# Interleaved row groups with a resident residual, a finer transpose ring, and paired output stores

A Trainium2 kernel in raw Bass, reviewed for correctness before it was run.

## The reference

~~~python
import numpy as np
import jax
import jax.numpy as jnp
def _softmax(x, axis=-1):
    return jax.nn.softmax(x, axis=axis)
def _gelu(x):
    return jax.nn.gelu(x, approximate=True)
def _silu(x):
    return jax.nn.silu(x)
def _sigmoid(x):
    return jax.nn.sigmoid(x)
def _layernorm(x, axis=-1, eps=1e-05):
    m = jnp.mean(x, axis=axis, keepdims=True)
    v = jnp.var(x, axis=axis, keepdims=True)
    return (x - m) / jnp.sqrt(v + eps)
def _scatter_add(tgt, idx, src, axis=0):
    return tgt.at[idx].add(src)
def _segment_sum(src, seg, n):
    return jax.ops.segment_sum(src, seg, n)
kernel_name = 'mk_adj_resnorm_d1_adj_r2_e74a3f'
def setup_inputs(seed: int=0):
    np.random.seed(seed)
    _w = jnp.asarray
    def _rec_inputs():
        import jax
        import jax.numpy as jnp
        _gk = jax.random.key(seed)
        x = -0.000929 + 1 * jax.random.normal(jax.random.fold_in(_gk, 1), (8192, 64), jnp.float32)
        _w = (1.0 + jnp.arange(8192, dtype=jnp.float32)) ** (-0.5)
        _w = _w / _w.mean()
        _pij = jnp.clip(0.000488281 * _w[:, None] * _w[None, :], 0.0, 1.0)
        _a = jax.random.uniform(jax.random.fold_in(_gk, 2), (8192, 8192)) < _pij
        _a = jnp.logical_or(_a, jnp.eye(8192, dtype=bool))
        _af = _a.astype(jnp.float32)
        _af = _af * jax.random.uniform(jax.random.fold_in(_gk, 3), (8192, 8192), jnp.float32, 0.05, 1)
        adj = _af
        return (x, adj)
    x, adj = _rec_inputs()
    def _L0_gnn_setup():
        import jax, jax.numpy as jnp
        import numpy as np
        P_DROP = 0.1
        key = jax.random.key(seed)
        k1, k2, k3 = jax.random.split(key, 3)
        N, D = (8192, 64)
        x = jax.random.normal(k1, (N, D), dtype=jnp.float32)
        adj = jax.random.uniform(k2, (N, N), dtype=jnp.float32)
        u = jax.random.uniform(k3, (N, D), dtype=jnp.float32)
        return {'x': x, 'adj': adj, 'u': u}
    _L0_gnn_all = _L0_gnn_setup()
    _L0_gnn_in = {k: v for k, v in _L0_gnn_all.items() if k in ('u',)}
    del _L0_gnn_all
    return {'x': x, 'adj': adj, 'L0_gnn_u': _L0_gnn_in['u']}
def reference(x, adj, L0_gnn_u):
    import jax
    import jax.numpy as jnp
    def _L0_gnn_ref(x, adj, u):
        import jax, jax.numpy as jnp
        import numpy as np
        P_DROP = 0.1
        keep = (u >= P_DROP).astype(x.dtype)
        x_drop = x * keep / (1.0 - P_DROP)
        return jnp.matmul(adj, x_drop)
    x = _layernorm(x + _L0_gnn_ref(x, adj, L0_gnn_u), axis=-1)
    return x
_drawn_inputs = setup_inputs
def setup_inputs(seed=0):
    import zlib
    import numpy as np
    out = dict(_drawn_inputs(seed))
    spreads = {}
    factors = {}
    for name, (base, spread) in spreads.items():
        noise = np.random.default_rng([zlib.crc32(name.encode()), seed]).standard_normal(out[name].shape)
        drawn = base * np.exp(spread * noise) if base else spread * noise
        out[name] = jnp.asarray(drawn.astype(out[name].dtype))
    for name, factor in factors.items():
        out[name] = (out[name] * factor).astype(out[name].dtype)
    return out
~~~

## The kernel before

This version passed the check below.

~~~python
from contextlib import ExitStack
import concourse.bass as bass
from concourse import mybir
F32 = mybir.dt.float32
ALU = mybir.AluOpType
P = 128
Q = 4
B = 32
P_DROP = 0.1
EPS = 1e-5
def build(nc, x, adj, u, out):
    N, D = x.shape
    ROWS = 512
    G = N // ROWS
    KQ = N // Q
    KC = 512
    C = KQ // KC
    J = KC // B
    TH = ROWS // B // 2
    UNITS = 2 * C
    RING = 4
    W = ROWS // P
    LOADED = 16 * Q
    assert G % 2 == 0 and UNITS % RING == 0 and C % 2 == 0 and 2 * D == P
    adj_v = adj.rearrange("(g t r) (q k) -> g q r t k", g=G, r=B, q=Q)
    x_v = x.rearrange("(q k s) d -> q s k d", q=Q, s=B)
    u_v = u.rearrange("(q k s) d -> q s k d", q=Q, s=B)
    x_rows = x.rearrange("(g p w) d -> g p (w d)", g=G, w=W)
    out_rows = out.rearrange("(g p w) d -> g p (w d)", g=G, w=W)
    with ExitStack() as ctx:
        def sb(name, shape):
            return ctx.enter_context(nc.sbuf_tensor(name, shape, F32))
        def psum(name, shape):
            return ctx.enter_context(nc.psum_tensor(name, shape, F32))
        def sem(name):
            return ctx.enter_context(nc.semaphore(name))
        adj_in = sb("adj_in", [P, RING, TH * KC])
        adj_t = sb("adj_t", [P, 2, J * ROWS])
        x_drop = sb("x_drop", [P, C * J, D])
        u_sb = sb("u_sb", [P, C * J, D])
        fold = sb("fold", [P, D])
        sums = sb("sums", [P, ROWS])
        x_res = sb("x_res", [P, 2, W * D])
        h = sb("h", [P, 2, W * D])
        stats = sb("stats", [P, W, 6])
        mean_var = sb("mean_var", [P, 2, W, 2])
        var_eps = sb("var_eps", [P, 2, W])
        neg_half = sb("neg_half", [P, W])
        rstd = sb("rstd", [P, W])
        y = sb("y", [P, 2, W * D])
        acc = [psum(f"acc{i}", [P, 512]) for i in range(2)]
        agg = psum("agg", [P, 512])
        adj_loaded = [sem(f"adj_loaded{i}") for i in range(RING)]
        x_loaded = sem("x_loaded")
        x_dropped = sem("x_dropped")
        unit_turned = sem("unit_turned")
        chunk_used = sem("chunk_used")
        sums_copied = sem("sums_copied")
        agg_ready = sem("agg_ready")
        res_loaded = [sem(f"res_loaded{i}") for i in range(2)]
        h_ready = sem("h_ready")
        stats_ready = sem("stats_ready")
        stats_aggregated = sem("stats_aggregated")
        var_ready = sem("var_ready")
        rstd_ready = sem("rstd_ready")
        centred = sem("centred")
        h_free = sem("h_free")
        out_stored = [sem(f"out_stored{i}") for i in range(2)]
        fold_step = sem("fold_step")
        const_ready = sem("const_ready")
        def load_units(eng, quads, g, units, first):
            for n in units:
                if not first or n >= RING:
                    eng.wait_ge(unit_turned, g * UNITS + n - RING + 1)
                c, half = n // 2, n % 2
                for q in quads:
                    dst = adj_in[q * B:(q + 1) * B, n % RING, :].rearrange("p (t k) -> p t k", t=TH)
                    src = adj_v[g, q, :, half * TH:(half + 1) * TH, c * KC:(c + 1) * KC]
                    eng.dma_start(dst, src).then_inc(adj_loaded[n % RING], 16)
        def load_stream(eng, quads):
            load_units(eng, quads, 0, range(2), True)
            for q in quads:
                eng.dma_start(x_drop[q * B:(q + 1) * B, :, :], x_v[q]).then_inc(x_loaded, 16)
                eng.dma_start(u_sb[q * B:(q + 1) * B, :, :], u_v[q]).then_inc(x_loaded, 16)
            load_units(eng, quads, 0, range(2, UNITS), True)
            with eng.Fori(1, G) as g:
                load_units(eng, quads, g, range(UNITS), False)
        block = ctx.enter_context(nc.Block())
        @block.sync
        def _(sp):
            load_stream(sp, (0, 1))
        @block.scalar
        def _(act):
            load_stream(act, (2, 3))
        @block.vector
        def _(dve):
            def turn_units(g, units, first):
                for n in units:
                    c, half = n // 2, n % 2
                    dve.wait_ge(adj_loaded[n % RING], (g * (UNITS // RING) + n // RING + 1) * LOADED)
                    if half == 0 and (not first or c >= 2):
                        dve.wait_ge(chunk_used, g * C + c - 1)
                    src = adj_in[:, n % RING, :].rearrange("p (t j r) -> p t j r", t=TH, j=J)
                    dst = adj_t[:, c % 2, :].rearrange("p (j t r) -> p t j r", j=J, r=B)
                    nc.vector.transpose(dst[:, half * TH:(half + 1) * TH], src).then_inc(unit_turned, 1)
            def copy_sums(g, b):
                dve.wait_ge(chunk_used, (g + 1) * C)
                nc.vector.tensor_copy(sums[:, :], acc[b][:, :]).then_inc(sums_copied, 1)
            def add_residual(g, b):
                dve.wait_ge(agg_ready, g + 1)
                dve.wait_ge(res_loaded[b], (g - b) * 8 + 16)
                dve.wait_ge(h_free, g + 1)
                nc.vector.scalar_tensor_tensor(out=h[:, b, :], in0=agg[:, 0:W * D], scalar=1.0 / (1.0 - P_DROP),
                                               in1=x_res[:, b, :], op0=ALU.mult, op1=ALU.add).then_inc(h_ready, 1)
            def row_stats(b):
                for w in range(W):
                    nc.vector.bn_stats(out=stats[:, w, :], in_=h[:, b, w * D:(w + 1) * D]).then_inc(stats_ready, 1)
            def aggregate_stats(b):
                for w in range(W):
                    nc.vector.bn_aggr(out=mean_var[:, b, w, :], in_=stats[:, w, :]).then_inc(stats_aggregated, 1)
            def add_eps(b):
                nc.vector.tensor_scalar(var_eps[:, b, :], mean_var[:, b, :, 1], EPS, None, ALU.add).then_inc(var_ready, 1)
            def group(g, b):
                turn_units(g, range(0, 2), False)
                copy_sums(g - 1, 1 - b)
                turn_units(g, range(2, 4), False)
                add_residual(g - 1, 1 - b)
                dve.wait_ge(h_ready, g)
                turn_units(g, range(4, 5), False)
                row_stats(1 - b)
                dve.wait_ge(stats_ready, g * W)
                turn_units(g, range(5, 6), False)
                aggregate_stats(1 - b)
                dve.wait_ge(stats_aggregated, g * W)
                turn_units(g, range(6, 7), False)
                add_eps(1 - b)
                turn_units(g, range(7, UNITS), False)
            turn_units(0, range(2), True)
            dve.wait_ge(x_loaded, 2 * Q * 16)
            for c in range(C):
                steps = slice(c * J, (c + 1) * J)
                nc.vector.scalar_tensor_tensor(out=x_drop[:, steps, :], in0=u_sb[:, steps, :], scalar=P_DROP,
                                               in1=x_drop[:, steps, :], op0=ALU.is_ge,
                                               op1=ALU.mult).then_inc(x_dropped, 1)
            turn_units(0, range(2, UNITS), True)
            group(1, 1)
            with dve.Fori(1, G // 2) as pair:
                group(2 * pair, 0)
                group(2 * pair + 1, 1)
            copy_sums(G - 1, 1)
            add_residual(G - 1, 1)
            dve.wait_ge(h_ready, G)
            row_stats(1)
            dve.wait_ge(stats_ready, G * W)
            aggregate_stats(1)
            dve.wait_ge(stats_aggregated, G * W)
            add_eps(1)
        @block.tensor
        def _(pe):
            def contract(g, b, chunks, first=False, bank_used=True):
                for c in chunks:
                    pe.wait_ge(unit_turned, g * UNITS + 2 * c + 2)
                    if first:
                        pe.wait_ge(x_dropped, c + 1)
                    if c == 0 and bank_used:
                        pe.wait_ge(sums_copied, g - 1)
                    for j in range(J):
                        half = j % 2
                        last = nc.tensor.matmul(acc[b][half * D:(half + 1) * D, :], x_drop[:, c * J + j, :],
                                                adj_t[:, c % 2, j * ROWS:(j + 1) * ROWS],
                                                start=(c == 0 and j < 2), stop=(c == C - 1 and j >= J - 2))
                    last.then_inc(chunk_used, 1)
            def fold_halves(g):
                pe.wait_ge(sums_copied, g + 1)
                for w in range(W):
                    last = nc.tensor.matmul(agg[:, w * D:(w + 1) * D],
                                            sums[:, :].rearrange("k (p w) -> k w p", w=W)[:, w, :], fold[:, :],
                                            start=True, stop=True)
                last.then_inc(agg_ready, 1)
            def group(g, b):
                contract(g, b, range(0, 1))
                fold_halves(g - 1)
                contract(g, b, range(1, C))
            contract(0, 0, range(C), first=True, bank_used=False)
            contract(1, 1, range(0, 1), bank_used=False)
            pe.wait_ge(const_ready, 1)
            fold_halves(0)
            contract(1, 1, range(1, C))
            with pe.Fori(1, G // 2) as pair:
                group(2 * pair, 0)
                group(2 * pair + 1, 1)
            fold_halves(G - 1)
        @block.gpsimd
        def _(pool):
            def load_residual(g, b, first):
                if not first:
                    pool.wait_ge(h_ready, g - 1)
                pool.dma_start(x_res[:, b, :], x_rows[g]).then_inc(res_loaded[b], 16)
            def normalise(g, b, first):
                pool.wait_ge(var_ready, g + 1)
                nc.gpsimd.tensor_tensor(rstd[:, :], var_eps[:, b, :], neg_half[:, :], ALU.pow).then_inc(rstd_ready, 1)
                if not first:
                    pool.wait_ge(out_stored[b], (g - b) * 8)
                y_rows = y[:, b, :].rearrange("p (w d) -> p w d", w=W)
                nc.gpsimd.tensor_tensor(y_rows, h[:, b, :].rearrange("p (w d) -> p w d", w=W),
                                        mean_var[:, b, :, 0:1].broadcast_to([P, W, D]),
                                        ALU.subtract).then_inc(centred, 1)
                pool.wait_ge(rstd_ready, g + 1)
                pool.wait_ge(centred, g + 1)
                last = nc.gpsimd.tensor_tensor(y_rows, y_rows, rstd[:, :].rearrange("p (w d) -> p w d", d=1).broadcast_to([P, W, D]),
                                               ALU.mult)
                last.then_inc(h_free, 1)
                pool.wait_ge(h_free, g + 3)
                pool.dma_start(out_rows[g], y[:, b, :]).then_inc(out_stored[b], 16)
            pool.sem_inc(h_free, 2)
            load_residual(0, 0, True)
            load_residual(1, 1, True)
            nc.gpsimd.memset(fold[:, :], 0.0).then_inc(fold_step, 1)
            nc.gpsimd.memset(neg_half[:, :], -0.5).then_inc(fold_step, 1)
            pool.wait_ge(fold_step, 2)
            nc.gpsimd.affine_select(out=fold[:, :], in_=fold[:, :], compare_op=ALU.not_equal, fill=1.0, base=0,
                                    pattern=[[-1, D]], channel_multiplier=1).then_inc(fold_step, 1)
            pool.wait_ge(fold_step, 3)
            nc.gpsimd.affine_select(out=fold[:, :], in_=fold[:, :], compare_op=ALU.not_equal, fill=1.0, base=-D,
                                    pattern=[[-1, D]], channel_multiplier=1).then_inc(const_ready, 1)
            for b in range(2):
                normalise(b, b, True)
                load_residual(b + 2, b, False)
            with pool.Fori(1, G // 2 - 1) as pair:
                for b in range(2):
                    normalise(2 * pair + b, b, False)
                    load_residual(2 * pair + b + 2, b, False)
            for b in range(2):
                normalise(G - 2 + b, b, False)
            for b in range(2):
                pool.wait_ge(out_stored[b], G // 2 * 16)
def kernel(x, adj, L0_gnn_u):
    import numpy as np
    import concourse.bacc as bacc
    from concourse.bass_utils import run_bass_kernel_spmd
    nc = bacc.Bacc("TRN2", target_bir_lowering=False, num_devices=1)
    arrays, args = {}, []
    for name, a in (("x", x), ("adj", adj), ("u", L0_gnn_u)):
        a = np.ascontiguousarray(a)
        arrays[name] = a
        args.append(nc.dram_tensor(name, a.shape, mybir.dt.from_np(a.dtype), kind="ExternalInput").ap())
    out = nc.dram_tensor("out", x.shape, F32, kind="ExternalOutput").ap()
    build(nc, *args, out)
    r = run_bass_kernel_spmd(nc, [arrays], core_ids=[0])
    return r.results[0]["out"]
~~~

## The change

The change regroups the adjacency rows so that each group of 512 takes 128 rows from each quarter of the matrix. The group's residual rows are then already in SBUF in the layout used for the matmul, so `x` is loaded once and serves both dropout and the residual add. Neighbouring rows share a partition (`E = 2`), which makes `x`, `u` and output runs 512 bytes long. The input ring becomes eight smaller units, and the output of two groups is stored together.

~~~diff
--- before.py
+++ after.py
@@ -9,39 +9,40 @@
 P_DROP = 0.1
 EPS = 1e-5
 def build(nc, x, adj, u, out):
     N, D = x.shape
-    ROWS = 512
-    G = N // ROWS
+    G = 16
+    ROWS = N // G
+    RP = ROWS // Q
+    TB = RP // B
     KQ = N // Q
     KC = 512
     C = KQ // KC
     J = KC // B
-    TH = ROWS // B // 2
-    UNITS = 2 * C
-    RING = 4
+    E = 2
+    UNITS = C * Q
+    RING = 8
     W = ROWS // P
     LOADED = 16 * Q
-    assert G % 2 == 0 and UNITS % RING == 0 and C % 2 == 0 and 2 * D == P
-    adj_v = adj.rearrange("(g t r) (q k) -> g q r t k", g=G, r=B, q=Q)
-    x_v = x.rearrange("(q k s) d -> q s k d", q=Q, s=B)
-    u_v = u.rearrange("(q k s) d -> q s k d", q=Q, s=B)
-    x_rows = x.rearrange("(g p w) d -> g p (w d)", g=G, w=W)
-    out_rows = out.rearrange("(g p w) d -> g p (w d)", g=G, w=W)
+    assert ROWS == 512 and G % 2 == 0 and UNITS % RING == 0 and C % 2 == 0 and 2 * D == P and W == TB
+    adj_v = adj.rearrange("(a g t r) (q k) -> g a q r t k", a=Q, t=TB, r=B, q=Q)
+    x_v = x.rearrange("(q k s e) d -> q s k (e d)", q=Q, s=B, e=E)
+    u_v = u.rearrange("(q k s e) d -> q s k (e d)", q=Q, s=B, e=E)
+    out_v = out.rearrange("(q k s e) d -> q s k (e d)", q=Q, s=B, e=E)
+    STEPS = C * J
     with ExitStack() as ctx:
         def sb(name, shape):
             return ctx.enter_context(nc.sbuf_tensor(name, shape, F32))
         def psum(name, shape):
             return ctx.enter_context(nc.psum_tensor(name, shape, F32))
         def sem(name):
             return ctx.enter_context(nc.semaphore(name))
-        adj_in = sb("adj_in", [P, RING, TH * KC])
+        adj_in = sb("adj_in", [P, RING, TB * KC])
         adj_t = sb("adj_t", [P, 2, J * ROWS])
-        x_drop = sb("x_drop", [P, C * J, D])
-        u_sb = sb("u_sb", [P, C * J, D])
+        x_sb = sb("x_sb", [P, STEPS * D])
+        x_drop = sb("x_drop", [P, STEPS * D])
         fold = sb("fold", [P, D])
         sums = sb("sums", [P, ROWS])
-        x_res = sb("x_res", [P, 2, W * D])
         h = sb("h", [P, 2, W * D])
         stats = sb("stats", [P, W, 6])
         mean_var = sb("mean_var", [P, 2, W, 2])
         var_eps = sb("var_eps", [P, 2, W])
@@ -56,36 +57,35 @@
         unit_turned = sem("unit_turned")
         chunk_used = sem("chunk_used")
         sums_copied = sem("sums_copied")
         agg_ready = sem("agg_ready")
-        res_loaded = [sem(f"res_loaded{i}") for i in range(2)]
         h_ready = sem("h_ready")
         stats_ready = sem("stats_ready")
         stats_aggregated = sem("stats_aggregated")
         var_ready = sem("var_ready")
         rstd_ready = sem("rstd_ready")
         centred = sem("centred")
         h_free = sem("h_free")
-        out_stored = [sem(f"out_stored{i}") for i in range(2)]
+        out_stored = sem("out_stored")
         fold_step = sem("fold_step")
         const_ready = sem("const_ready")
-        def load_units(eng, quads, g, units, first):
+        def load_units(eng, quads, g, units, ring_used):
             for n in units:
-                if not first or n >= RING:
+                if ring_used or n >= RING:
                     eng.wait_ge(unit_turned, g * UNITS + n - RING + 1)
-                c, half = n // 2, n % 2
+                c, a = n // Q, n % Q
                 for q in quads:
-                    dst = adj_in[q * B:(q + 1) * B, n % RING, :].rearrange("p (t k) -> p t k", t=TH)
-                    src = adj_v[g, q, :, half * TH:(half + 1) * TH, c * KC:(c + 1) * KC]
+                    dst = adj_in[q * B:(q + 1) * B, n % RING, :].rearrange("p (t k) -> p t k", t=TB)
+                    src = adj_v[g, a, q, :, :, c * KC:(c + 1) * KC]
                     eng.dma_start(dst, src).then_inc(adj_loaded[n % RING], 16)
         def load_stream(eng, quads):
-            load_units(eng, quads, 0, range(2), True)
             for q in quads:
-                eng.dma_start(x_drop[q * B:(q + 1) * B, :, :], x_v[q]).then_inc(x_loaded, 16)
-                eng.dma_start(u_sb[q * B:(q + 1) * B, :, :], u_v[q]).then_inc(x_loaded, 16)
-            load_units(eng, quads, 0, range(2, UNITS), True)
+                part = slice(q * B, (q + 1) * B)
+                eng.dma_start(x_sb[part, :].rearrange("p (k f) -> p k f", f=E * D), x_v[q]).then_inc(x_loaded, 16)
+                eng.dma_start(x_drop[part, :].rearrange("p (k f) -> p k f", f=E * D), u_v[q]).then_inc(x_loaded, 16)
+            load_units(eng, quads, 0, range(UNITS), False)
             with eng.Fori(1, G) as g:
-                load_units(eng, quads, g, range(UNITS), False)
+                load_units(eng, quads, g, range(UNITS), True)
         block = ctx.enter_context(nc.Block())
         @block.sync
         def _(sp):
             load_stream(sp, (0, 1))
@@ -93,26 +93,28 @@
         def _(act):
             load_stream(act, (2, 3))
         @block.vector
         def _(dve):
-            def turn_units(g, units, first):
+            def turn_units(g, units, buffers_used=True):
                 for n in units:
-                    c, half = n // 2, n % 2
+                    c, a = n // Q, n % Q
                     dve.wait_ge(adj_loaded[n % RING], (g * (UNITS // RING) + n // RING + 1) * LOADED)
-                    if half == 0 and (not first or c >= 2):
+                    if a == 0 and (buffers_used or c >= 2):
                         dve.wait_ge(chunk_used, g * C + c - 1)
-                    src = adj_in[:, n % RING, :].rearrange("p (t j r) -> p t j r", t=TH, j=J)
-                    dst = adj_t[:, c % 2, :].rearrange("p (j t r) -> p t j r", j=J, r=B)
-                    nc.vector.transpose(dst[:, half * TH:(half + 1) * TH], src).then_inc(unit_turned, 1)
+                    src = adj_in[:, n % RING, :].rearrange("p (t k s e) -> p e t k s", t=TB, s=B, e=E)
+                    dst = adj_t[:, c % 2, :].rearrange("p (k e a t r) -> p a e t k r", e=E, a=Q, t=TB, r=B)[:, a]
+                    for e in range(E):
+                        last = nc.vector.transpose(dst[:, e], src[:, e])
+                    last.then_inc(unit_turned, 1)
             def copy_sums(g, b):
                 dve.wait_ge(chunk_used, (g + 1) * C)
                 nc.vector.tensor_copy(sums[:, :], acc[b][:, :]).then_inc(sums_copied, 1)
             def add_residual(g, b):
                 dve.wait_ge(agg_ready, g + 1)
-                dve.wait_ge(res_loaded[b], (g - b) * 8 + 16)
                 dve.wait_ge(h_free, g + 1)
                 nc.vector.scalar_tensor_tensor(out=h[:, b, :], in0=agg[:, 0:W * D], scalar=1.0 / (1.0 - P_DROP),
-                                               in1=x_res[:, b, :], op0=ALU.mult, op1=ALU.add).then_inc(h_ready, 1)
+                                               in1=x_sb[:, bass.ds(g * (W * D), W * D)], op0=ALU.mult,
+                                               op1=ALU.add).then_inc(h_ready, 1)
             def row_stats(b):
                 for w in range(W):
                     nc.vector.bn_stats(out=stats[:, w, :], in_=h[:, b, w * D:(w + 1) * D]).then_inc(stats_ready, 1)
             def aggregate_stats(b):
@@ -120,30 +122,28 @@
                     nc.vector.bn_aggr(out=mean_var[:, b, w, :], in_=stats[:, w, :]).then_inc(stats_aggregated, 1)
             def add_eps(b):
                 nc.vector.tensor_scalar(var_eps[:, b, :], mean_var[:, b, :, 1], EPS, None, ALU.add).then_inc(var_ready, 1)
             def group(g, b):
-                turn_units(g, range(0, 2), False)
+                turn_units(g, range(0, 4))
                 copy_sums(g - 1, 1 - b)
-                turn_units(g, range(2, 4), False)
+                turn_units(g, range(4, 8))
                 add_residual(g - 1, 1 - b)
                 dve.wait_ge(h_ready, g)
-                turn_units(g, range(4, 5), False)
+                turn_units(g, range(8, 9))
                 row_stats(1 - b)
                 dve.wait_ge(stats_ready, g * W)
-                turn_units(g, range(5, 6), False)
+                turn_units(g, range(9, 10))
                 aggregate_stats(1 - b)
                 dve.wait_ge(stats_aggregated, g * W)
-                turn_units(g, range(6, 7), False)
+                turn_units(g, range(10, 11))
                 add_eps(1 - b)
-                turn_units(g, range(7, UNITS), False)
-            turn_units(0, range(2), True)
+                turn_units(g, range(11, UNITS))
             dve.wait_ge(x_loaded, 2 * Q * 16)
             for c in range(C):
-                steps = slice(c * J, (c + 1) * J)
-                nc.vector.scalar_tensor_tensor(out=x_drop[:, steps, :], in0=u_sb[:, steps, :], scalar=P_DROP,
-                                               in1=x_drop[:, steps, :], op0=ALU.is_ge,
-                                               op1=ALU.mult).then_inc(x_dropped, 1)
-            turn_units(0, range(2, UNITS), True)
+                steps = slice(c * J * D, (c + 1) * J * D)
+                nc.vector.scalar_tensor_tensor(out=x_drop[:, steps], in0=x_drop[:, steps], scalar=P_DROP,
+                                               in1=x_sb[:, steps], op0=ALU.is_ge, op1=ALU.mult).then_inc(x_dropped, 1)
+            turn_units(0, range(UNITS), buffers_used=False)
             group(1, 1)
             with dve.Fori(1, G // 2) as pair:
                 group(2 * pair, 0)
                 group(2 * pair + 1, 1)
@@ -158,24 +158,25 @@
         @block.tensor
         def _(pe):
             def contract(g, b, chunks, first=False, bank_used=True):
                 for c in chunks:
-                    pe.wait_ge(unit_turned, g * UNITS + 2 * c + 2)
+                    pe.wait_ge(unit_turned, g * UNITS + (c + 1) * Q)
                     if first:
                         pe.wait_ge(x_dropped, c + 1)
                     if c == 0 and bank_used:
                         pe.wait_ge(sums_copied, g - 1)
                     for j in range(J):
                         half = j % 2
-                        last = nc.tensor.matmul(acc[b][half * D:(half + 1) * D, :], x_drop[:, c * J + j, :],
+                        i = c * J + j
+                        last = nc.tensor.matmul(acc[b][half * D:(half + 1) * D, :], x_drop[:, i * D:(i + 1) * D],
                                                 adj_t[:, c % 2, j * ROWS:(j + 1) * ROWS],
                                                 start=(c == 0 and j < 2), stop=(c == C - 1 and j >= J - 2))
                     last.then_inc(chunk_used, 1)
             def fold_halves(g):
                 pe.wait_ge(sums_copied, g + 1)
+                of_w = sums[:, :].rearrange("f (q k s e) -> f k e q s", q=Q, s=B, e=E)
                 for w in range(W):
-                    last = nc.tensor.matmul(agg[:, w * D:(w + 1) * D],
-                                            sums[:, :].rearrange("k (p w) -> k w p", w=W)[:, w, :], fold[:, :],
+                    last = nc.tensor.matmul(agg[:, w * D:(w + 1) * D], of_w[:, w // E, w % E], fold[:, :],
                                             start=True, stop=True)
                 last.then_inc(agg_ready, 1)
             def group(g, b):
                 contract(g, b, range(0, 1))
@@ -191,31 +192,27 @@
                 group(2 * pair + 1, 1)
             fold_halves(G - 1)
         @block.gpsimd
         def _(pool):
-            def load_residual(g, b, first):
-                if not first:
-                    pool.wait_ge(h_ready, g - 1)
-                pool.dma_start(x_res[:, b, :], x_rows[g]).then_inc(res_loaded[b], 16)
-            def normalise(g, b, first):
+            def normalise(g, b):
                 pool.wait_ge(var_ready, g + 1)
                 nc.gpsimd.tensor_tensor(rstd[:, :], var_eps[:, b, :], neg_half[:, :], ALU.pow).then_inc(rstd_ready, 1)
-                if not first:
-                    pool.wait_ge(out_stored[b], (g - b) * 8)
-                y_rows = y[:, b, :].rearrange("p (w d) -> p w d", w=W)
-                nc.gpsimd.tensor_tensor(y_rows, h[:, b, :].rearrange("p (w d) -> p w d", w=W),
-                                        mean_var[:, b, :, 0:1].broadcast_to([P, W, D]),
+                h_rows = h[:, b, :].rearrange("p (w d) -> p w d", w=W)
+                nc.gpsimd.tensor_tensor(h_rows, h_rows, mean_var[:, b, :, 0:1].broadcast_to([P, W, D]),
                                         ALU.subtract).then_inc(centred, 1)
                 pool.wait_ge(rstd_ready, g + 1)
                 pool.wait_ge(centred, g + 1)
-                last = nc.gpsimd.tensor_tensor(y_rows, y_rows, rstd[:, :].rearrange("p (w d) -> p w d", d=1).broadcast_to([P, W, D]),
-                                               ALU.mult)
-                last.then_inc(h_free, 1)
-                pool.wait_ge(h_free, g + 3)
-                pool.dma_start(out_rows[g], y[:, b, :]).then_inc(out_stored[b], 16)
+                nc.gpsimd.tensor_tensor(y[:, b, :].rearrange("p (w d) -> p w d", w=W), h_rows,
+                                        rstd[:, :].rearrange("p (w d) -> p w d", d=1).broadcast_to([P, W, D]),
+                                        ALU.mult).then_inc(h_free, 1)
+            def store(pair):
+                pool.wait_ge(h_free, 2 * pair + 4)
+                blocks = 2 * W // E
+                for q in range(Q):
+                    pool.dma_start(out_v[q, :, bass.ds(pair * blocks, blocks), :],
+                                   y[q * B:(q + 1) * B, :, :].rearrange("p b (k f) -> p (b k) f", f=E * D)
+                                   ).then_inc(out_stored, 16)
             pool.sem_inc(h_free, 2)
-            load_residual(0, 0, True)
-            load_residual(1, 1, True)
             nc.gpsimd.memset(fold[:, :], 0.0).then_inc(fold_step, 1)
             nc.gpsimd.memset(neg_half[:, :], -0.5).then_inc(fold_step, 1)
             pool.wait_ge(fold_step, 2)
             nc.gpsimd.affine_select(out=fold[:, :], in_=fold[:, :], compare_op=ALU.not_equal, fill=1.0, base=0,
@@ -223,18 +220,16 @@
             pool.wait_ge(fold_step, 3)
             nc.gpsimd.affine_select(out=fold[:, :], in_=fold[:, :], compare_op=ALU.not_equal, fill=1.0, base=-D,
                                     pattern=[[-1, D]], channel_multiplier=1).then_inc(const_ready, 1)
             for b in range(2):
-                normalise(b, b, True)
-                load_residual(b + 2, b, False)
-            with pool.Fori(1, G // 2 - 1) as pair:
+                normalise(b, b)
+            store(0)
+            with pool.Fori(1, G // 2) as pair:
+                pool.wait_ge(out_stored, pair * Q * 16)
                 for b in range(2):
-                    normalise(2 * pair + b, b, False)
-                    load_residual(2 * pair + b + 2, b, False)
-            for b in range(2):
-                normalise(G - 2 + b, b, False)
-            for b in range(2):
-                pool.wait_ge(out_stored[b], G // 2 * 16)
+                    normalise(2 * pair + b, b)
+                store(pair)
+            pool.wait_ge(out_stored, G // 2 * Q * 16)
 def kernel(x, adj, L0_gnn_u):
     import numpy as np
     import concourse.bacc as bacc
     from concourse.bass_utils import run_bass_kernel_spmd
~~~

## The check

The check is the build for the chip, then a run in the instruction-level simulator with its race detector on. The run must end, and the outputs must be finite and agree with the reference within bounds. The ways it can end:

A. it passes
B. a data race: two accesses to the same memory (SBUF, PSUM or DRAM) that nothing orders, a PSUM bank conflict among them
C. a semaphore race: a wait that different increments can meet, or an increment or clear that is not ordered with a wait and can change what the wait sees
D. deadlock or hang: instructions wait on each other for ever, whether the build finds the cycle, the simulator stops, or the run times out
E. NaN or inf turns up in an output or on the way
F. wrong values: finite, but they differ from the reference by more than the check allows
G. a read of memory that was never written or still holds another tile's data, or an access out of bounds
H. the build refuses the kernel: no space, an operand or instruction that the hardware rules do not allow, or a check of the builder such as low-precision accumulation
I. the chip stops the program with an error

## The review, before the run

**Layout.** `adj_v` gives group g the rows a·2048 + g·128 + t·32 + r. A unit lands as `adj_in[q*32+r, slot, t*512+k']`. The source view reads column k·64 + 2s + e, and the destination offset is (2k+e)·512 + a·128 + t·32 + r. Step j = 2k+e on partition q·32+s therefore holds column q·2048 + c·512 + k·64 + 2s + e. `x_v` puts exactly that row of `x` at `x_sb[:, i*D:(i+1)*D]`, and the dropout writes it to the same columns of `x_drop`, so the contraction agrees.

**Fold and residual.** Column m = q·128 + kk·64 + 2s + e is picked by `of_w[:, w // E, w % E]`, so `agg` row q·32+s, block w is global row q·2048 + (2g+kk)·64 + 2s + e. `x_sb[:, bass.ds(g * (W * D), W * D)]` holds the same rows, and its last slice ends at 15·256+256 = 4096, the tensor's width. The store writes k = 4·pair + 2b + kk, so eight pairs cover all 32 values.

**Operand shapes.** The transpose keeps three free dimensions on the destination, as before. Its source now has an inner step of 2. The fold's stationary operand is now [128, 4, 32], 128 columns in two free dimensions. Only an unusually strict builder check would refuse either.

**Input ring.** Each slot use gets 4 DMAs × 16 = 64 = `LOADED`. The DVE waits for (2g + n//8 + 1)·64. A reload waits for `unit_turned` ≥ 16g+n−7, exactly the slot's last user. Only the e=1 transpose increments. The e=0 one relies on the in-order VectorE queue, as PE already relies on order behind `last.then_inc(chunk_used, 1)`.

**`adj_t`.** PE waits for 16g+4(c+1). The DVE waits for `chunk_used` ≥ 4g+c−1 at a==0, which covers chunk 4g+c−2 in the same half.

**`acc`, `sums`, `agg`.** The order is unchanged. `sums_copied` ≥ g−1 guards the bank. The fold precedes the remaining chunks on PE, so the next copy cannot overtake it. The three PSUM tensors occupy separate banks.

**`x_sb`, `x_drop`.** Eight DMAs give 128, and the DVE waits for `2 * Q * 16` = 128. The dropout overwrites `u` in place, element for element.

**`h`, `mean_var`, `var_eps`.** The DVE rewrites buffer b for group g after `h_free` ≥ g+1, so the multiply of g−2 is done. The in-place subtract follows `var_ready`, which comes after the DVE's own waits on `stats_ready` and `stats_aggregated`.

**`y`.** `store` waits for 2·pair+4, which is the 2 initial increments plus all multiplies so far. The next pair waits for `pair * Q * 16` = 64·pair, all earlier stores. The final wait is 512.

**Deadlock.** Units 0–3 need only the previous group's chunks, and the copy needs 4g. The fold needs that copy and chunk 0, and units 8 and 12 need 4g+1 and 4g+2. No cycle appears.

**Space and numerics.** About 167 KiB per partition is allocated. The Trainium skill's SBUF page gives about 208 KiB usable. The arithmetic stays fp32, with the same scale and statistics.

**Least trusted place.** `rstd` has one buffer, and the old wait `h_free` ≥ g+3 after each multiply is gone. Inside a pair, the `pow` of group 2p+1 rewrites `rstd` behind the multiply of 2p that reads it. `var_ready` ≥ 2p+2 does not close this, because the DVE had only waited for `h_free` ≥ 2p+2, the multiply of 2p−1.

What remains is Pool program order. Both instructions touch each partition through the same core, and the Trainium skill's GPSIMD page says a core starts the next instruction after finishing its own share. This is a write after a read, not the stale-read case. It is sound on the machine, and a race is reported only if the detector demands a semaphore for write-after-read on one engine. The read-after-write pairs keep their waits on `rstd_ready` and `centred`.

A 0.57, B 0.26, C 0.02, D 0.02, E 0.01, F 0.03, G 0.01, H 0.07, I 0.01

Forecast: A.

## The result

The version was refused by the build.

~~~text
AssertionError: matmul: the stationary operand (lhsT) lowers to [[512, 128], [128, 4], [2, 32]], which must be a [K, M] pattern with exactly one free dimension (got 3 dims including the partition dim); slice or rearrange lhsT so its free dims merge (the compiler back end: "RHS AP can only have one free dimension")
  line 243, in kernel: build(nc, *args, out)
  line 158, in build: @block.tensor
  line 188, in _: fold_halves(0)
  line 178, in fold_halves: last = nc.tensor.matmul(agg[:, w * D:(w + 1) * D], of_w[:, w // E, w % E], fold[:, :],
~~~

## The repair

A later version passed the same check. Against the failing version:

~~~diff
--- before.py
+++ after.py
@@ -47,7 +47,7 @@
         mean_var = sb("mean_var", [P, 2, W, 2])
         var_eps = sb("var_eps", [P, 2, W])
         neg_half = sb("neg_half", [P, W])
-        rstd = sb("rstd", [P, W])
+        rstd = sb("rstd", [P, 2, W])
         y = sb("y", [P, 2, W * D])
         acc = [psum(f"acc{i}", [P, 512]) for i in range(2)]
         agg = psum("agg", [P, 512])
@@ -107,7 +107,11 @@
                     last.then_inc(unit_turned, 1)
             def copy_sums(g, b):
                 dve.wait_ge(chunk_used, (g + 1) * C)
-                nc.vector.tensor_copy(sums[:, :], acc[b][:, :]).then_inc(sums_copied, 1)
+                src = acc[b][:, :].rearrange("f (q k s e) -> f e q k s", q=Q, s=B, e=E)
+                dst = sums[:, :].rearrange("f (k e q s) -> f e q k s", q=Q, s=B, e=E)
+                for e in range(E):
+                    last = nc.vector.tensor_copy(dst[:, e], src[:, e])
+                last.then_inc(sums_copied, 1)
             def add_residual(g, b):
                 dve.wait_ge(agg_ready, g + 1)
                 dve.wait_ge(h_free, g + 1)
@@ -173,9 +177,8 @@
                     last.then_inc(chunk_used, 1)
             def fold_halves(g):
                 pe.wait_ge(sums_copied, g + 1)
-                of_w = sums[:, :].rearrange("f (q k s e) -> f k e q s", q=Q, s=B, e=E)
                 for w in range(W):
-                    last = nc.tensor.matmul(agg[:, w * D:(w + 1) * D], of_w[:, w // E, w % E], fold[:, :],
+                    last = nc.tensor.matmul(agg[:, w * D:(w + 1) * D], sums[:, w * P:(w + 1) * P], fold[:, :],
                                             start=True, stop=True)
                 last.then_inc(agg_ready, 1)
             def group(g, b):
@@ -195,14 +198,14 @@
         def _(pool):
             def normalise(g, b):
                 pool.wait_ge(var_ready, g + 1)
-                nc.gpsimd.tensor_tensor(rstd[:, :], var_eps[:, b, :], neg_half[:, :], ALU.pow).then_inc(rstd_ready, 1)
+                nc.gpsimd.tensor_tensor(rstd[:, b, :], var_eps[:, b, :], neg_half[:, :], ALU.pow).then_inc(rstd_ready, 1)
                 h_rows = h[:, b, :].rearrange("p (w d) -> p w d", w=W)
                 nc.gpsimd.tensor_tensor(h_rows, h_rows, mean_var[:, b, :, 0:1].broadcast_to([P, W, D]),
                                         ALU.subtract).then_inc(centred, 1)
                 pool.wait_ge(rstd_ready, g + 1)
                 pool.wait_ge(centred, g + 1)
                 nc.gpsimd.tensor_tensor(y[:, b, :].rearrange("p (w d) -> p w d", w=W), h_rows,
-                                        rstd[:, :].rearrange("p (w d) -> p w d", d=1).broadcast_to([P, W, D]),
+                                        rstd[:, b, :].rearrange("p (w d) -> p w d", d=1).broadcast_to([P, W, D]),
                                         ALU.mult).then_inc(h_free, 1)
             def store(pair):
                 pool.wait_ge(h_free, 2 * pair + 4)
~~~

## Which parts matter

Each of these was run through the same check:

- only the part of the repair at lines 176 to 178 (from `of_w = sums[:, :].rearrange("f (q k s e) -> f k e q s", q=Q, s=B, e=E)`) of the failing version: failed with a data race ("RaceCondition: Single-core race (core 0) / WRITE(rstd) without proper synchronization with prior op READ(rstd) which is Pool instruction #12, but this WRITE is only synchronized with Pool instructions through #11. / Prior Instruction I-1268 :  PL TensorTensor wait:S[centred]>=1 out=[dt.float32@y_set:[[512, 128], [1, 256]]] in=[dt.float32@h_set:[[512, 128], [1, 256]], dt.float32@rstd_set:[[4, 128], [1, 4], [0, 64]]] op=AluOpType.mult  update:S[h_free]++1")
- the repair without its part at lines 50 to 50 (from `rstd = sb("rstd", [P, W])`) of the failing version: was refused by the build ("IndexError: too many indices for AP: access pattern is 2-dimensional, but 3 were indexed /   line 246, in kernel: build(nc, *args, out) /   line 197, in build: @block.gpsimd")
- the repair without its part at lines 110 to 110 (from `nc.vector.tensor_copy(sums[:, :], acc[b][:, :]).then_inc(sums_copied, `) of the failing version: gave wrong values ("output 0 (8192, 64): relative error 9.880e-01 (under 2e-2 is asked for); farthest at (4441, 8): -2.6042001247406006 for 2.8009767532348633")
- the repair without its part at lines 198 to 198 (from `nc.gpsimd.tensor_tensor(rstd[:, :], var_eps[:, b, :], neg_half[:, :], `) of the failing version: was refused by the build ("AssertionError: tensor_tensor free size mismatch: AP[0] has 8 elements per partition, AP[1] has 4 elements per partition /   line 246, in kernel: build(nc, *args, out) /   line 197, in build: @block.gpsimd")
- the repair without its part at lines 205 to 205 (from `rstd[:, :].rearrange("p (w d) -> p w d", d=1).broadcast_to([P, W, D]),`) of the failing version: was refused by the build ("ValueError: Input dims and shape must have the same length. input_dims = [["p"], ["w", "d"]], input_shape = [128, 2, 4] /   line 246, in kernel: build(nc, *args, out) /   line 197, in build: @block.gpsimd")
- only the part of the repair at lines 50 to 50 (from `rstd = sb("rstd", [P, W])`) of the failing version: was refused by the build, as before

## Why

**The refused line.** The build stopped in `fold_halves(0)`, at the matmul whose stationary operand is `of_w[:, w // E, w % E]`. The view `"f (q k s e) -> f k e q s"` with q=4, s=32, e=2 leaves k=2 on the 512 columns of `sums`. Its element steps are 1 for e, 2 for s, 64 for k and 128 for q.

Fixing k and e leaves q and s: [128, 4] and [2, 32]. The inner run covers 2 × 32 = 64 elements, but the next step is 128, so the two cannot merge into one. With the partition step of 512 this is the printed `[[512, 128], [128, 4], [2, 32]]`. The builder wants exactly one free dimension.

The version before used `"k (p w) -> k w p"`, which is 128 columns at a single step of 4. The new row grouping spreads a block's 128 columns over four separated runs, because each group now holds 128 rows from each of four quarters.

**What cures it.** Two parts of the repair belong together. `copy_sums` now permutes while it leaves PSUM: column q·128 + k·64 + 2s + e goes to k·256 + e·128 + q·32 + s. With w = 2k + e that is w·128 + q·32 + s. The fold then takes `sums[:, w * P:(w + 1) * P]`, 128 contiguous columns in the order that `x_sb` and the store expect.

The fold part replaces the refused line itself; the repair without it was not run. A run shows that the copy part is needed too. Without the part at line 110 the values are wrong, with relative error 9.880e-01. Slice w is then quarter w's columns, not block w gathered from all quarters. So the pair is a real cure: the same selection, moved to an engine whose operand may have more dimensions.

**A second fault behind the first.** With only lines 176 to 178 replaced, the build goes through and the run ends in a data race on `rstd`. The prior read is a multiply that waits for `S[centred]>=1`. The code waits for `centred` ≥ g+1, so this is group 0's multiply. The next write of `rstd` in program order is the `pow` of group 1.

The old `normalise` waited for `h_free` ≥ g+3 after every multiply. The change moved that wait into `store`, once per two groups. Inside the first pair, only `var_ready` ≥ 2 stands between the first multiply and the second `pow`. That does not imply group 0's multiply, since the DVE's `h_free` ≥ 2 is met by `pool.sem_inc(h_free, 2)`.

Lines 50, 198 and 205 of the repair give `rstd` one buffer per b. Reuse of a buffer then falls behind `store`'s wait for 2·pair+4, so the accesses are ordered and not merely hidden from the checker. These three lines do nothing for the refused matmul, and leaving out any one alone only makes the build refuse an index or a shape.

**What is not settled.** The permuting copy and the fold lines without the `rstd` lines were not run; the same race is expected, since nothing in them touches `rstd`. The wrong order of `sums` would also be present in the run with lines 176 to 178 alone, but the race came first.

## On a chip

The refused matmul never reaches a chip: the tool message quotes the compiler back end as refusing such an operand, and nothing shown says what the silicon would do with it. The `rstd` overwrite behind it may do no harm, since the Trainium skill's GPSIMD page says a Q7 core starts the next instruction when it finishes its share and every partition here stays on one core; that is an inference, and no chip run is shown.

## The review in hindsight

The review reached the faulty operand and waved it through: "The fold's stationary operand is now [128, 4, 32], 128 columns in two free dimensions. Only an unusually strict builder check would refuse either." It judged the stationary operand together with the VectorE transpose's operands, did not ask whether a matmul takes fewer free dimensions, and left H at 0.07.

The code offered a warning before any run. Every stationary operand in the version before had one free dimension: `x_drop[:, c * J + j, :]`, and `sums` at a single step of 4. The new view has steps 128 and 2 with 32 elements in the inner run, and 64 is not 128, so it was the first that could not merge. An operand form that no passing line used deserved a real chance for H.

The review's least trusted place was a second way to fail this check. It worked out correctly that `var_ready` does not order the second `pow` of a pair behind the first multiply. It then leaned on "Pool program order" and put B at 0.26. The run with only lines 176 to 178 replaced shows that the detector does demand an explicit order for this write after a read. Passing was therefore the wrong forecast even apart from the matmul.

The index derivation for the fold and the residual agrees with the repair's permutation.

## What to carry to other kernels

When a change regroups rows or columns, write out the step and count of every matmul operand after slicing. Outside the DoubleRow modes, the builder accepts a stationary operand only if its free dimensions merge into one, which for two dimensions needs outer step = inner step × inner count. If they do not merge and the operand is filled by a copy out of PSUM, that copy can permute and give the matmul a contiguous slice. When a wait is moved to run less often, list every single-buffered tile it protected: here the race detector reported a write after a read between two GpSimd instructions that no wait ordered.
